# A change to a kernel

A Trainium2 kernel in raw Bass. Each change is traced through the code before it is run; then its result is given, and at the end why.

## The inputs

The reference program's inputs, by name, type and shape:

~~~text
x: float32 [12500, 160]
src: int32 [212500]
dst: int32 [212500]
edge_attr_3: float32 [212500, 3]
edge_attr_4: float32 [212500, 4]
edge_attr_64: float32 [212500, 64]
node_vec1: float32 [12500, 1]
L0_gnn_ln1_w0: float32 [64]
L0_gnn_ln1_b0: float32 [64]
L0_gnn_ln1_w1: float32 [32]
L0_gnn_ln2_w0: float32 [64]
L0_gnn_ln2_b0: float32 [64]
L0_gnn_ln2_w1: float32 [32]
L0_gnn_msrc_ws: float32 [64, 64]
L0_gnn_msrc_wv: float32 [32, 32]
L0_gnn_mdst_ws: float32 [64, 64]
L0_gnn_mdst_bs: float32 [64]
L0_gnn_mdst_wv: float32 [32, 32]
L0_gnn_rw1: float32 [64, 64]
L0_gnn_rb1: float32 [64]
L0_gnn_rg1: float32 [64]
L0_gnn_rbe1: float32 [64]
L0_gnn_rw2: float32 [64, 64]
L0_gnn_rb2: float32 [64]
L0_gnn_rg2: float32 [64]
L0_gnn_rbe2: float32 [64]
L0_gnn_rw3: float32 [64, 224]
L0_gnn_roff: float32 [224]
L0_gnn_lin_ws: float32 [96, 128]
L0_gnn_lin_bs: float32 [128]
L0_gnn_lin_wv: float32 [128, 32]
L0_gnn_alpha_dot: float32 [8, 8]
L0_gnn_proj_ws: float32 [64, 64]
L0_gnn_proj_bs: float32 [64]
L0_gnn_proj_wv: float32 [32, 32]
L0_gnn_f1_ws: float32 [64, 192]
L0_gnn_f1_bs: float32 [192]
L0_gnn_f1_wv: float32 [32, 64]
L0_gnn_f2_ws: float32 [128, 64]
L0_gnn_f2_bs: float32 [64]
L0_gnn_f2_wv: float32 [64, 32]
L1_gnn_lin1_ws: float32 [64, 64]
L1_gnn_lin1_wv: float32 [32, 32]
L1_gnn_fc_w1: float32 [64, 64]
L1_gnn_fc_w2: float32 [64, 224]
L1_gnn_sc_ws: float32 [64, 96]
L1_gnn_sc_wv: float32 [32, 32]
L1_gnn_lin2_ws: float32 [96, 96]
L1_gnn_lin2_wv: float32 [128, 32]
~~~

## The kernel

This version passes the check below. Parts that the changes do not touch are left out, as marked.

~~~python
from contextlib import ExitStack
import numpy as np
import concourse.bass as bass
from concourse import mybir
F32 = mybir.dt.float32
I32 = mybir.dt.int32
BF16 = mybir.dt.bfloat16
ALU = mybir.AluOpType
ACT = mybir.ActivationFunctionType
AX = mybir.AxisListType
P = 128
Q = 32
NODES, EDGES = 12500, 212500
S, V, D = 64, 32, 3
VD = V * D
FEAT = S + VD
HEADS = 8
WN = 2 * S + 3 * V
TILES = -(-EDGES // P)
BLOCKS = -(-NODES // P)
UNIT = 4
ITER = 2 * UNIT
ITERS = -(-(TILES + BLOCKS - 1) // ITER)
STEPS = ITERS * ITER
STEP_COLS = -(-(STEPS + 2 * ITER) // P)
TABLE = STEP_COLS * P
NB = 7
NODE_ITERS = BLOCKS // NB
assert NODE_ITERS * NB == BLOCKS
EPS = 1e-5
BIG = 1e30
# ... lines 32 to 38 stand in the diff
PAIR_STEPS = PAIR_ITERS * PAIR_ITER
PAIR_COLS = -(-(PAIR_STEPS + SLOTS * PAIR_ITER) // P)
PAIR_TABLE = PAIR_COLS * P
TABLES = "natural_log_exp_and_others"
SILU_TABLES = "silu_and_others"
KEYED = HEADS + 1
MSG = FEAT + HEADS
CHAN = 2 * S + VD + V + VD
CONV_ROW = S + 4 * V
REC = 6
AGG_A, AGG_B = S + VD + V + P, 2 * P
AGG = AGG_A + AGG_B
CONV_PLANES = (1, 2, 0, 1)
PLANE_AT = (3, 1, 2)
def bc(ap, axis, n):
    a = ap.unsqueeze(axis)
    shape = list(a.shape)
    shape[axis] = n
    return a.broadcast_to(shape)
# ... lines 58 to 62 left out
    def sb(self, name, shape, dt=F32):
        return self.ctx.enter_context(self.nc.sbuf_tensor(f"{self.tag}_{name}", shape, dt))
# ... lines 65 to 72 left out
class Chain:
    def __init__(self, engine, sem, turn=0, per=0):
        self.engine, self.sem, self.base, self.n, self.per = engine, sem, turn * per, 0, per
# ... lines 76 to 102 left out
def phase_steps(nc, tag, tiles, cols, spare, dst_first, dst_last, step_tile, step_block, step_base):
    with ExitStack() as ctx:
# ... lines 105 to 117 left out
        acc = a.sb("acc", [P, 3, cols])
# ... lines 119 to 123 left out
        with nc.Block() as block:
# ... lines 125 to 139 left out
            def _(dve):
# ... lines 141 to 161 left out
                for col in range(cols):
                    for n, what in enumerate((ones, dshift)):
                        c.link(v.scalar_tensor_tensor(junk[:, n, :], start[:, :], sf[:, col:col + 1], what[:, :],
                                                      ALU.is_le, ALU.mult, accum_out=acc[:, n, col:col + 1]))
                    if spare:
                        c.link(v.scalar_tensor_tensor(junk[:, 0, :], start[:, :], sf1[:, col:col + 1], dshift[:, :],
                                                      ALU.is_le, ALU.mult, accum_out=acc[:, 2, col:col + 1]))
                c.link(v.tensor_scalar(tf[:, 0, :], acc[:, 0, :], -1.0, None, ALU.add))
                c.link(v.tensor_tensor(tf[:, 1, :], acc[:, 1, :], sf[:, :], ALU.add))
                c.link(v.tensor_scalar(tf[:, 1, :], tf[:, 1, :], float(BLOCKS), None, ALU.min))
                c.link(v.tensor_scalar(tf[:, 2, :], tf[:, 1, :], float(P), None, ALU.mult))
                if spare:
                    c.link(v.tensor_tensor(acc[:, 2, :], acc[:, 2, :], sf1[:, :], ALU.add))
# ... lines 175 to 208 left out
        cols = slice(b % 4 * P, b % 4 * P + P)
        t.transpose(banks[0:VD, 2 + b // 4, cols], src[:, b, S:FEAT], ident[:, :])
        last = t.transpose(banks[0:S, b // 4, cols], src[:, b, 0:S], ident[:, :])
    return last
def turned(banks, rows, first):
    for n, cols in enumerate((4 * P, (NB - 4) * P)):
# ... lines 215 to 220 left out
def phase_nodes_in(nc, x, w, src_table, dst_feat):
    with ExitStack() as ctx:
        a = Arena(nc, ctx, "nin")
        banks = a.banks()
# ... lines 225 to 246 left out
        with nc.Block() as block:
# ... lines 248 to 252 left out
            def _(sp):
                n = 0
                for dst, src in ((w_s[:, 0:S], w["msrc_ws"]), (w_s[:, S:], w["mdst_ws"]), (bias[:, :], spread(w["mdst_bs"])),
                                 (g_s[:, :], col_of(w["ln1_w0"])), (b_s[:, :], col_of(w["ln1_b0"]))):
                    sp.dma_start(dst, src).then_inc(weights, 16)
# ... lines 258 to 324 left out
def phase_edges(nc, attention, x_table, esT, src_dst, geometry, step_tile, step_block, step_base, w,
# ... lines 326 to 334 left out
    with ExitStack() as ctx:
        a = Arena(nc, ctx, "att" if attention else "conv")
        banks = a.banks()
        BX, BV, BM, BW, BT, BL = 0, 1, 2, 3, 4, 6
        ident, number = a.sb("ident", [P, P]), a.sb("number", [P, P])
        net = [a.sb(f"net{n}", [P, P]) for n in range(layers)]
        mean = a.sb("mean", [P, P])
        w_last = a.sb("w_last", [P, WN])
# ... lines 343 to 355 left out
        hid = [a.sb(f"hid{n}", [P, UNIT * P]) for n in range(layers)]
        idx = [a.sb(f"idx{h}", [P, UNIT, 2], I32) for h in range(2)]
        geo = [a.sb(f"geo{h}", [P, UNIT, g_cols]) for h in range(2)]
        src = [a.sb(f"src{h}", [P, UNIT, FEAT]) for h in range(2)]
        dstf, rel = a.sb("dstf", [P, UNIT]), a.sb("rel", [P, UNIT])
        valid = a.sb("valid", [P, 2, UNIT])
        onehot = [a.sb(f"onehot{h}", [P, UNIT * P]) for h in range(2)]
# ... lines 363 to 384 left out
        (cleared, ident_ready, zeroed, weights, prepared, tables, prep_chain, es_landed, x_done, v_done, sq_done,
# ... lines 386 to 388 left out
         ea_done, u2_done, r2_done, sl_done, ad_done, post_done, agg_done, acc_done, first_ready, sp_passed, pool_passed) = (sem[n] for n in names)
# ... lines 390 to 398 left out
        with nc.Block() as block:
            @block.sync
            def _(sp):
# ... lines 402 to 442 left out
                def load_es(j):
                    for u in range(ITER):
                        t = tile_of(ITER * j + u)
                        sp.dma_start(es[u // UNIT * S:u // UNIT * S + S, u % UNIT * P:u % UNIT * P + P],
                                     esT[bass.ds(t, 1), :, :].rearrange("a r p -> (a r) p")).then_inc(es_landed, 16)
# ... lines 448 to 459 left out
                def store(k, h):
                    hold(sp, sp_passed, (post_done, k + 1))
                    sp.dma_start(messages[:, bass.ds(UNIT * k, UNIT), :], msg[h][:, :, :]).then_inc(msg_stored[h], 16)
                    sp.dma_start(keyed[:, bass.ds(UNIT * k, UNIT), :], key[h][:, :, :]).then_inc(key_stored[h], 16)
# ... lines 464 to 469 left out
                with sp.Fori(0, ITERS) as i:
                    for h in range(2):
# ... lines 472 to 474 left out
                        load_half(k, h, wait_idx, lambda: hold(sp, sp_passed, (prod_done, k - 1)))
# ... lines 476 to 489 left out
            def _(pool):
# ... lines 491 to 506 left out
                with pool.Fori(0, ITERS) as i:
                    for h in range(2):
# ... lines 509 to 511 left out
                        else:
                            pool.wait_ge(prod_done, k - 1)
# ... lines 514 to 517 left out
            def _(pe):
# ... lines 519 to 529 left out
                def turn_onehot(k, h):
                    pe.wait_ge(oh_done, k + 1)
# ... lines 532 to 560 left out
                def turn_channels(k, h):
                    pe.wait_ge(prod_done, k + 1)
# ... lines 563 to 584 left out
                def aggregate(k, h):
                    pe.wait_ge(post_done, k + 1)
                    pe.wait_ge(acc_done, UNIT * k + 1)
                    for pair, bank in enumerate((BM, BV)):
                        for n in range(2):
                            u = 2 * pair + n
                            last = t.matmul(banks[:, bank, n * mcols:n * mcols + mcols], onehot[h][:, u * P:u * P + P],
                                            msg[h][:, u, :], start=True, stop=True)
                        last.then_inc(agg_done, 1)
# ... lines 594 to 626 left out
            def _(act):
# ... lines 628 to 651 left out
                def onehot_out(k, h):
                    act.wait_ge(ohT_done, k + 1)
                    s.activation(onehotT[:, :], banks[:, BT, :], ACT.Copy).then_inc(oht_done, 1)
# ... lines 655 to 666 left out
                def channels_out(k):
                    for c, rows in enumerate((P, P, VD)):
                        act.wait_ge(bt_done, 3 * k + c + 1)
                        s.activation(chT[0:rows, c, :], banks[0:rows, BT + c % 2, :], ACT.Copy).then_inc(bev_done, 1)
                def scalars_out(k, h, i):
# ... lines 672 to 674 left out
                    for pair in range(2):
                        bank = banks[:, BL + pair, :].rearrange("p (u c) -> p u c", u=2)
                        us = slice(2 * pair, 2 * pair + 2)
                        if attention:
                            s.activation(ea[:, us, :], bank[:, :, OUT_S:OUT_S + S], ACT.Exp, scale=-1.0).then_inc(ea_done, 1)
# ... lines 680 to 719 left out
            def _(dve):
# ... lines 721 to 750 left out
                else:
# ... lines 752 to 761 left out
                    v.memset(sums[:, :, :], 0.0).then_inc(acc_done, 1)
                v.memset(rowsum[:, :, :], 0.0).then_inc(prepared, 1)
                def one_hots(k, h, i):
                    dve.wait_ge(idx_landed[h], 16 * UNIT * (i + 1))
                    v.tensor_copy(dstf[:, :], idx[h][:, :, 1]).then_inc(df_done, 1)
                    dve.wait_ge(df_done, k + 1)
                    v.tensor_tensor(rel[:, :], dstf[:, :], base[:, bass.ds(UNIT * k, UNIT)], ALU.subtract).then_inc(rel_done, 1)
                    dve.wait_ge(rel_done, k + 1)
                    for u in range(UNIT):
                        last = v.tensor_scalar(onehot[h][:, u * P:u * P + P], number[:, :], rel[:, u:u + 1], None, ALU.is_equal)
                    last.then_inc(oh_done, 1)
                    if attention:
                        v.tensor_scalar(valid[:, 0, :], rel[:, :], 0.0, None, ALU.is_ge).then_inc(val_done, 1)
                        dve.wait_ge(val_done, 2 * k + 1)
                        v.scalar_tensor_tensor(valid[:, 1, :], rel[:, :], float(P - 1), valid[:, 0, :],
                                               ALU.is_le, ALU.mult).then_inc(val_done, 1)
                        dve.wait_ge(val_done, 2 * k + 2)
                        v.scalar_tensor_tensor(dkey[h][:, :], dstf[:, :], 1.0, valid[:, 1, :],
                                               ALU.add, ALU.mult).then_inc(key_done, 1)
                        dve.wait_ge(geo_landed[h], 16 * UNIT * (i + 1))
                        v.tensor_tensor(gsq[:, :, :], geo[h][:, :, :], geo[h][:, :, :], ALU.mult).then_inc(gsq_done, 1)
                        dve.wait_ge(gsq_done, 2 * k + 1)
                        v.tensor_reduce(glen[h][:, :], gsq[:, :, :], AX.X, ALU.add).then_inc(gsq_done, 1)
                        dve.wait_ge(gsq_done, 2 * k + 2)
                        v.tensor_scalar(glen[h][:, :], glen[h][:, :], 1e-12, None, ALU.add).then_inc(glen_done, 1)
# ... lines 787 to 797 left out
                def endpoints(k, h, i):
                    dve.wait_ge(src_landed[h], 16 * UNIT * (i + 1))
                    if attention:
# ... lines 801 to 805 left out
                        for pair in range(2):
                            dve.wait_ge(m_done, 2 * k + pair + 1)
                            us = slice(2 * pair, 2 * pair + 2)
                            v.tensor_tensor(m[:, us, :], banks[:, BM, 0:2 * FEAT].rearrange("p (u c) -> p u c", u=2),
                                            src[h][:, us, :], ALU.add).then_inc(madd_done, 1)
# ... lines 811 to 817 left out
                def products(k, h):
                    raw = m if attention else src[h]
                    dve.wait_ge(madd_done, (2 if attention else 1) * (k + 1))
                    dve.wait_ge(yx_done, k + 1)
                    mv = raw[:, :, S:FEAT].rearrange("p u (c d) -> p u c d", d=D)
                    y = yx[h]
                    v.tensor_tensor(p0[:, :, :, :], mv, bc(y[:, :, 0:3], 2, V), ALU.mult).then_inc(p_done, 1)
                    v.tensor_tensor(p1[:, :, :, :], mv, bc(y[:, :, 1:4], 2, V), ALU.mult)
                    v.tensor_tensor(p2[:, :, :, :], mv, bc(y[:, :, 2:5], 2, V), ALU.mult).then_inc(p_done, 1)
                    dve.wait_ge(p_done, 2 * k + 2)
                    v.tensor_reduce(dot[:, :, :], p0[:, :, :, :], AX.X, ALU.add).then_inc(dot_done, 1)
                    dve.wait_ge(dot_done, k + 1)
                    for d in range(D):
                        last = v.tensor_tensor(p0[:, :, :, d], p1[:, :, :, (d + 1) % 3], p2[:, :, :, (d + 2) % 3], ALU.subtract)
                    last.then_inc(cross_done, 1)
                def weigh(k, h):
# ... lines 834 to 846 left out
                    v.tensor_tensor(ch[h][:, :, C5:CHAN].rearrange("p u (c d) -> p u c d", d=D), p0[:, :, :, :],
                                    bc(wS[:, :, 2 * S + 2 * V:WN], 3, D), ALU.mult).then_inc(prod_done, 1)
# ... lines 849 to 851 left out
                def finish(k, h):
                    dve.wait_ge(act_post, k + 1)
                    for pair in range(2):
                        bank = banks[:, BL + pair, :].rearrange("p (u c) -> p u c", u=2)
                        us = slice(2 * pair, 2 * pair + 2)
# ... lines 857 to 861 left out
                    for pair in range(2):
                        bank = banks[:, BL + pair, :].rearrange("p (u c) -> p u c", u=2)
                        us = slice(2 * pair, 2 * pair + 2)
# ... lines 865 to 870 left out
                    for pair in range(2):
                        bank = banks[:, BL + pair, :].rearrange("p (u c) -> p u c", u=2)
                        us = slice(2 * pair, 2 * pair + 2)
# ... lines 874 to 877 left out
                    v.tensor_tensor(ea[:, :, :], ra[:, :, :], bc(adot[:, :], 1, UNIT), ALU.mult).then_inc(ad_done, 1)
# ... lines 879 to 881 left out
                def accumulate(k):
                    bs = [dve.value_load(blocks_sb[0:1, bass.ds(UNIT * k + u, 1)], min_val=0, max_val=BLOCKS)
                          for u in range(UNIT)]
                    for u in range(UNIT):
                        if u % 2 == 0:
                            dve.wait_ge(agg_done, 2 * k + u // 2 + 1)
                        at = sums[:, bass.ds(bs[u], 1), :].rearrange("p a f -> p (a f)")
                        dve.wait_ge(acc_done, UNIT * k + u + 1)
                        v.tensor_tensor(at, at, banks[:, (BM, BV)[u // 2], u % 2 * mcols:u % 2 * mcols + mcols],
                                        ALU.add).then_inc(acc_done, 1)
# ... lines 892 to 934 left out
def phase_softmax(nc, keyed):
    L = STEPS
    with ExitStack() as ctx:
        a = Arena(nc, ctx, "smax")
        banks = a.banks()
# ... lines 940 to 954 left out
        with nc.Block() as block:
# ... lines 956 to 971 left out
            def _(dve):
# ... lines 973 to 978 left out
                for turn in range(2):
# ... lines 980 to 989 left out
                    dve.wait_ge(ends_turned, turn + 1)
# ... lines 991 to 994 left out
                    dve.wait_ge(enter_turned, turn + 1)
# ... lines 996 to 1005 left out
            def _(pe):
                t = nc.tensor
                pe.wait_ge(ident_ready, 1)
                for turn in range(2):
                    pe.wait_ge(ends_ready, turn + 1)
# ... lines 1011 to 1013 left out
                    pe.wait_ge(carried, turn + 1)
# ... lines 1015 to 1021 left out
def phase_attend(nc, messages, keyed, step_block, step_base, sums):
    BANK = 3
    with ExitStack() as ctx:
        a = Arena(nc, ctx, "attend")
        banks = a.banks()
        number = a.sb("number", [P, P])
# ... lines 1028 to 1031 left out
        rel = [a.sb(f"rel{h}", [P, ITER]) for h in range(2)]
        onehot = [a.sb(f"onehot{h}", [P, ITER, P]) for h in range(2)]
        wm = [a.sb(f"wm{h}", [P, ITER, MSG]) for h in range(2)]
        (tables, numbered, rel_done, oh_done, wm_done, agg_done, acc_done, sp_passed) = (a.sem(n) for n in (
# ... lines 1036 to 1038 left out
        with nc.Block() as block:
            @block.sync
            def _(sp):
                sp.dma_start(blocks_sb[:, :], row_of(step_block)).then_inc(tables, 16)
                sp.dma_start(base[:, :], spread(step_base)).then_inc(tables, 16)
                def load(j, h):
                    sp.dma_start(msg[h][:, :, :], messages[:, bass.ds(ITER * j, ITER), :]).then_inc(landed[h], 16)
                    sp.dma_start(kd[h][:, :, :], view[:, bass.ds(ITER * j, ITER), :]).then_inc(landed[h], 16)
# ... lines 1047 to 1054 left out
            def _(pool):
# ... lines 1056 to 1058 left out
                def weigh(j, h, i):
                    pool.wait_ge(landed[h], 32 * (i + 1))
                    if not isinstance(j, int):
                        pool.wait_ge(agg_done, j - 1)
# ... lines 1063 to 1075 left out
            def _(pe):
                t = nc.tensor
                def aggregate(j, h):
                    pe.wait_ge(oh_done, j + 1)
                    pe.wait_ge(wm_done, j + 1)
                    if not isinstance(j, int):
                        pe.wait_ge(acc_done, ITER * (j - 1))
                    for u in range(ITER):
                        last = t.matmul(banks[:, 3 * h + u // BANK, u % BANK * MSG:u % BANK * MSG + MSG],
                                        onehot[h][:, u, :], wm[h][:, u, :], start=True, stop=True)
                    last.then_inc(agg_done, 1)
# ... lines 1087 to 1092 left out
            def _(dve):
                v = nc.vector
                def one_hots(j, h, i):
                    dve.wait_ge(landed[h], 32 * (i + 1))
                    if not isinstance(j, int):
                        dve.wait_ge(agg_done, j - 1)
                    v.scalar_tensor_tensor(rel[h][:, :], kd[h][:, :, HEADS], -1.0, base[:, bass.ds(ITER * j, ITER)],
                                           ALU.add, ALU.subtract).then_inc(rel_done, 1)
                    dve.wait_ge(rel_done, j + 1)
                    for u in range(ITER):
                        last = v.tensor_scalar(onehot[h][:, u, :], number[:, :], rel[h][:, u:u + 1], None, ALU.is_equal)
                    last.then_inc(oh_done, 1)
                def accumulate(j, h):
                    dve.wait_ge(agg_done, j + 1)
                    for u in range(ITER):
                        b = dve.value_load(blocks_sb[0:1, bass.ds(ITER * j + u, 1)], min_val=0, max_val=BLOCKS)
                        at = sums[:, bass.ds(b, 1), :].rearrange("p a f -> p (a f)")
                        dve.wait_ge(acc_done, ITER * j + u + 1)
                        v.tensor_tensor(at, at, banks[:, 3 * h + u // BANK, u % BANK * MSG:u % BANK * MSG + MSG],
                                        ALU.add).then_inc(acc_done, 1)
                dve.wait_ge(tables, 32)
                dve.wait_ge(numbered, 1)
                v.memset(sums[:, :, :], 0.0).then_inc(acc_done, 1)
# ... lines 1116 to 1124 left out
def phase_nodes_mid(nc, x, attr, w, w1, sums, x_mid, src_table):
# ... lines 1126 to 1128 left out
    with ExitStack() as ctx:
        a = Arena(nc, ctx, "mid")
        banks = a.banks()
# ... lines 1132 to 1151 left out
        wait = lambda e, n, i: e.wait_ge(sem[n], i + 1)
        def bank3(first, b, n=FEAT):
            return banks[:, (first + b // 3) % 8, b % 3 * n:b % 3 * n + n]
        def groups(first, per=3):
            for g in range(0, NB, per):
                yield (first + g // per) % 8, g, min(per, NB - g)
        with nc.Block() as block:
# ... lines 1159 to 1165 left out
            def _(sp):
                done = q("weights")
                n = 0
                for dst, src in ((proj_s[:, :], w["proj_ws"]), (proj_b[:, :], spread(w["proj_bs"])),
# ... lines 1170 to 1173 left out
                    sp.dma_start(dst, src).then_inc(done, 16)
# ... lines 1175 to 1194 left out
            def _(dve):
# ... lines 1196 to 1199 left out
                with dve.Fori(0, NODE_ITERS) as i:
# ... lines 1201 to 1205 left out
                    v.tensor_copy(at[:, :], attr_sb[:, bass.ds(i * NB, NB)])
                    for lo, hi in ((0, S), (S, FEAT)):
                        last = v.tensor_tensor(xn[:, :, lo:hi].rearrange("p b (n c) -> p b n c", n=HEADS),
                                               su[:, :, lo:hi].rearrange("p b (n c) -> p b n c", n=HEADS),
                                               bc(den[:, :, :], 3, (hi - lo) // HEADS), ALU.mult)
# ... lines 1211 to 1216 left out
                    c.link(v.tensor_tensor(x1[:, :, 0:S], x1[:, :, 0:S], bc(proj_b[:, :], 1, NB), ALU.add))
# ... lines 1218 to 1226 left out
                    v.tensor_tensor(ff[:, :, 0:F1S], ff[:, :, 0:F1S], bc(at[:, :], 2, F1S), ALU.mult).then_inc(q("ffs_done"), 1)
# ... lines 1228 to 1231 left out
                    for b in range(NB):
                        fv = ff[:, b, F1S:].rearrange("p (c d) -> p c d", d=D)
                        last = v.tensor_tensor(fv, fv, bc(eb[:, b, P:F1S], 2, D), ALU.mult)
                    last.then_inc(q("gated"), 1)
                    wait(dve, "mapped2", i)
                    for bank, b, n in groups(6):
                        last = v.tensor_tensor(cs[:, b:b + n, :], banks[:, bank, 0:n * FEAT].rearrange("p (b f) -> p b f", b=n),
                                               bc(at[:, b:b + n], 2, FEAT), ALU.mult)
                    c.link(last)
                    c.link(v.tensor_tensor(out[:, :, 0:S], bc(f2_b[:, :], 1, NB), bc(at[:, :], 2, S), ALU.mult))
# ... lines 1242 to 1246 left out
                    v.tensor_tensor(out[:, :, :], cs[:, :, :], bc(stat[:, 0, :], 2, FEAT), ALU.mult).then_inc(q("xl_done"), 1)
                    wait(dve, "mapped3", i)
                    for bank, b, n in groups(4, 2):
                        last = v.tensor_tensor(ho[:, b:b + n, :], banks[:, bank, 0:n * CONV_ROW].rearrange("p (b f) -> p b f", b=n),
                                               bc(at[:, b:b + n], 2, CONV_ROW), ALU.mult)
# ... lines 1252 to 1254 left out
            def _(act):
                s = nc.scalar
                s.preload_act_table_set(TABLES)
                def copy_out(turned_sem, out_sem, i):
                    wait(act, turned_sem, i)
                    for p, cols in turned(banks, S, 0):
                        s.activation(sT[0:S, cols], p, ACT.Copy)
                    for p, cols in turned(banks, VD, 2):
                        last = s.activation(vT[:, cols], p, ACT.Copy)
                    last.then_inc(q(out_sem), 1)
                act.wait_ge(q("weights"), 16 * W)
                with act.Fori(0, NODE_ITERS) as i:
# ... lines 1267 to 1279 left out
                    for first, dst, rows in ((0, sT, P), (2, vT, VD), (4, v2T, VD)):
                        for p, cols in turned(banks, rows, first):
                            last = s.activation(dst[0:rows, cols], p, ACT.Copy)
# ... lines 1283 to 1288 left out
            def _(pe):
# ... lines 1290 to 1292 left out
                def two_maps(first, per, n, ws, wv, out_sem, done_sem, i):
                    wait(pe, out_sem, i)
                    for b in range(NB):
                        p = banks[:, first + b // per, b % per * n:b % per * n + n]
                        cols = slice(b * P, b * P + P)
# ... lines 1298 to 1300 left out
                with pe.Fori(0, NODE_ITERS) as i:
# ... lines 1302 to 1307 left out
                    for b in range(NB):
                        p = banks[:, (4 + b) % 8, :]
                        cols = slice(b * P, b * P + P)
# ... lines 1311 to 1314 left out
                    for first, lo, hi in ((0, 0, P), (2, F1S, F1S + VD), (4, F1S + VD, F1S + 2 * VD)):
                        for b in range(NB):
                            last = t.transpose(banks[0:hi - lo, first + b // 4, b % 4 * P:b % 4 * P + P], ff[:, b, lo:hi], ident[:, :])
                    last.then_inc(q("turned3"), 1)
                    wait(pe, "out3", i)
                    for b in range(NB):
                        p = bank3(6, b)
                        cols = slice(b * P, b * P + P)
# ... lines 1323 to 1327 left out
                    turn_features(t, banks, out, ident).then_inc(q("turned4"), 1)
                    two_maps(4, 2, CONV_ROW, l1_s, l1_v, "out4", "mapped3", i)
def phase_conv(nc, x_table, record, step_tile, step_block, step_base, w1, agg):
    T = 2 * PAIR_ITER
    BX, BW, BA = 0, 1, 3
    O_5, O_A, O_P = 0, 2 * V, S + 4 * V
    O_1, O_3, O_S2 = O_P, O_P + S, O_P + S + VD
    with ExitStack() as ctx:
        a = Arena(nc, ctx, "conv")
        banks = a.banks()
        number = a.sb("number", [P, P])
        net, w_last = a.sb("net", [P, P]), a.sb("w_last", [P, WN])
        tiles_sb, blocks_sb = a.sb("tiles_sb", [1, PAIR_TABLE], I32), a.sb("blocks_sb", [1, PAIR_TABLE], I32)
        base, keep = a.sb("base", [P, PAIR_TABLE]), a.sb("keep", [P, PAIR_TABLE])
# ... lines 1342 to 1350 stand in the diff
        (zeroed, numbered, tables, weights, scaled_w, prep, x_done, hid_done, w_done, prod_done, agg_done, acc_done,
         oh_done, soh_done, src0_done, dot_done, dst_done, rel_done, p_done, half_done, sp_passed, pool_passed) = (
            a.sem(n) for n in ("zeroed", "numbered", "tables", "weights", "scaled_w", "prep", "x_done", "hid_done",
                               "w_done", "prod_done", "agg_done", "acc_done", "oh_done", "soh_done", "src0_done",
                               "dot_done", "dst_done", "rel_done", "p_done", "half_done", "sp_passed",
                               "pool_passed"))
        dirs, dir_done = a.sb("dirs", [P, T, D]), a.sem("dir_done")
        stored = [a.sem(f"stored{r}") for r in range(RING)]
        rec_landed = [a.sem(f"rec_landed{q}") for q in range(SLOTS)]
        src_landed = [a.sem(f"src_landed{q}") for q in range(SLOTS)]
        es = [q[:, :, 0:P] for q in pair]
        geo = [q[:, :, P:P + 2 * REC].rearrange("p s (u c) -> p s u c", u=2)[:, :, :, 2:REC] for q in pair]
        ends = [q[:, :, P:P + 2 * REC].bitcast(I32).rearrange("p s (u c) -> p s u c", u=2)[:, :, :, 0:2] for q in pair]
        rows = agg.rearrange("(b p) f -> b p f", p=P)
        W = 2 * (1 + 4)
        def turn_of(i, j):
            return i * (BODY // SLOTS) + j // SLOTS
        with nc.Block() as block:
            @block.sync
            def _(sp):
# ... lines 1371 to 1377 left out
                for h in range(2):
                    r = slice(h * S, h * S + S)
                    sp.dma_start(net[r, r], w1["fc_w1"]).then_inc(weights, 16)
                    sp.dma_start(w_last[r, 0:S], fc2[:, S:2 * S]).then_inc(weights, 16)
                    sp.dma_start(w_last[r, S:2 * S], fc2[:, 0:S]).then_inc(weights, 16)
                    sp.dma_start(w_last[r, 2 * S:2 * S + V], fc2[:, 2 * S:2 * S + V]).then_inc(weights, 16)
                    sp.dma_start(w_last[r, 2 * S + V:WN], fc2[:, 2 * S + V:WN]).then_inc(weights, 16)
                sp.wait_ge(tables, 48)
                def load(it, q):
                    _, ts = nc.values_load_multi_w_load_instructions(
                        tiles_sb[0:1, bass.ds(PAIR_ITER * it, PAIR_ITER)], (mybir.EngineType.SP,), min_val=0, max_val=PAIRS - 1)
                    for n in range(PAIR_ITER):
                        sp.dma_start(pair[q][:, n, :], record[bass.ds(ts[n], 1), :, :].rearrange("a p c -> (a p) c"))\
                            .then_inc(rec_landed[q], 16)
                for q in range(SLOTS):
                    load(q, q)
                with sp.Fori(0, PAIR_ITERS // BODY) as i:
                    for j in range(BODY):
                        it, q = BODY * i + j, j % SLOTS
                        hold(sp, sp_passed, (x_done, it + 1), (soh_done, it + 1), (src0_done, it + 1), (dot_done, it + 1),
                             (src_landed[q], 16 * T * (turn_of(i, j) + 1)))
                        load(it + SLOTS, q)
                        _, bs = nc.values_load_multi_w_load_instructions(
                            blocks_sb[0:1, bass.ds(PAIR_ITER * it, PAIR_ITER)], (mybir.EngineType.SP,), min_val=0, max_val=BLOCKS + RING - 1)
                        for n in range(PAIR_ITER):
                            g = PAIR_ITER * it + n
                            hold(sp, sp_passed, (stored[n], 16 * (it + 1)))
                            hold(sp, sp_passed, (acc_done, 4 + 2 * (g + 1)))
                            sp.dma_start(rows[bass.ds(bs[n], 1), :, :].rearrange("a p f -> (a p) f"), acc[n][:, :])\
                                .then_inc(stored[n], 16)
                for q in range(SLOTS):
                    sp.wait_ge(rec_landed[q], 16 * PAIR_ITER * (PAIR_ITERS // SLOTS + 1))
# ... lines 1410 to 1412 left out
            def _(pool):
                g = nc.gpsimd
                g.iota(number[:, :], pattern=[[1, P]], base=0, channel_multiplier=0,
                       allow_small_or_imprecise_dtypes=True).then_inc(numbered, 1)
                g.memset(net[:, :], 0.0).then_inc(zeroed, 1)
                def gather(q, turn):
                    hold(pool, pool_passed, (rec_landed[q], 16 * PAIR_ITER * (turn + 1)))
                    for u in range(T):
                        g.indirect_dma_start(out=src[q][:, u, 0, :], out_offset=None, in_=x_table[:, :],
                                             in_offset=bass.IndirectOffsetOnAxis(ap=ends[q][:, u // 2, u % 2, 0:1], axis=0))\
# ... lines 1423 to 1425 left out
                with pool.Fori(0, PAIR_ITERS // BODY) as i:
                    for j in range(BODY):
                        it = BODY * i + j
                        pool.wait_ge(prod_done, PAIR_ITER * it + 1)
                        gather((j + AHEAD) % SLOTS, turn_of(i, j + AHEAD))
                for q in range(SLOTS):
                    pool.wait_ge(src_landed[q], 16 * T * (PAIR_ITERS // SLOTS + (q < AHEAD)))
            @block.tensor
            def _(pe):
                t = nc.tensor
                def net_map(it, q, turn):
                    pe.wait_ge(rec_landed[q], 16 * PAIR_ITER * (turn + 1))
                    if not isinstance(it, int):
                        pe.wait_ge(hid_done, it)
# ... lines 1440 to 1451 stand in the diff
                    pe.wait_ge(soh_done, it + 1)
# ... lines 1453 to 1468 stand in the diff
                pe.wait_ge(scaled_w, 1)
                net_map(0, 0, 0)
                edge_weights(0, 0, 0, 0)
                with pe.Fori(0, PAIR_ITERS // BODY) as i:
                    for j in range(BODY):
                        it, h = BODY * i + j, j % 2
                        net_map(it + 1, (j + 1) % SLOTS, turn_of(i, j + 1))
                        for n in range(PAIR_ITER):
                            g = PAIR_ITER * it + n
                            if n < PAIR_ITER - 1:
# ... lines 1479 to 1485 stand in the diff
                s.preload_act_table_set(SILU_TABLES)
                def hidden(it, h):
# ... lines 1488 to 1500 stand in the diff
                    act.wait_ge(src_landed[q], 16 * T * (turn + 1))
                    for u in range(T):
                        last = s.activation(src[q][:, u, 1, 0:FEAT], src[q][:, u, 0, 0:FEAT], ACT.Copy,
                                            scale=geo[q][:, u // 2, u % 2, 0:1])
                    last.then_inc(src0_done, 1)
# ... lines 1506 to 1537 stand in the diff
                    v.tensor_tensor(p0[:, :, :, :], src[q][:, :, 0, S:FEAT].rearrange("p u (d c) -> p u d c", d=D),
                                    bc(dirs[:, :, :], 3, V), ALU.mult).then_inc(p_done, 1)
                    dve.wait_ge(p_done, it + 1)
# ... lines 1541 to 1555 stand in the diff
                                    bc(w[:, :, 2 * S:2 * S + V], 2, D),
                                    x[:, :, 1, S:FEAT].rearrange("p u (d c) -> p u d c", d=D), ALU.mult)
                    w5 = bc(w[:, :, 2 * S + 2 * V:WN], 2, 2)
                    for k in range(2):
                        v.tensor_tensor(out[:, :, 4 * V * k:4 * V * k + 2 * V].rearrange("p u (d c) -> p u d c", d=2), w5,
                                        x[:, :, 0, S + 2 * V * k:S + 2 * V * k + 2 * V].rearrange("p u (d c) -> p u d c", d=2),
# ... lines 1562 to 1571 stand in the diff
                                               ALU.mult, ALU.add).then_inc(acc_done, 1)
                dve.sem_inc(prod_done, 1)
                dve.wait_ge(tables, 48)
                v.tensor_tensor(keep[:, 1:], base[:, 1:], base[:, 0:PAIR_TABLE - 1], ALU.is_equal)
                v.memset(keep[:, 0:1], 0.0).then_inc(prep, 1)
                v.memset(acc[RING - 1][:, :], 0.0).then_inc(acc_done, 4)
                dve.wait_ge(weights, 16 * W)
                f = float(S) ** -0.5
                v.tensor_scalar(net[:, :], net[:, :], f, None, ALU.mult)
                v.tensor_scalar(w_last[:, 0:2 * S + V], w_last[:, 0:2 * S + V], f, None, ALU.mult)
                v.tensor_scalar(w_last[:, 2 * S + V:2 * S + 2 * V], w_last[:, 2 * S + V:2 * S + 2 * V], f * 3.0 ** -0.5, None, ALU.mult)
                v.tensor_scalar(w_last[:, 2 * S + 2 * V:WN], w_last[:, 2 * S + 2 * V:WN], f * 2.0 ** -0.5, None, ALU.mult)\
                    .then_inc(scaled_w, 1)
# ... lines 1585 to 1607 stand in the diff
    PARTS = -(-ROW // P)
    WIDTH = [min(P, ROW - k * P) for k in range(PARTS)]
    FIRST = [0, 0, S + V, S + V, 0, S + V]
    with ExitStack() as ctx:
        a = Arena(nc, ctx, "out")
        banks = a.banks()
        ident = a.sb("ident", [P, P])
        big = [a.sb(f"big{k}", [P, M]) for k in range(PARTS)]
        attr_sb = a.sb("attr_sb", [P, BLOCKS])
        row = [a.sb(f"row{h}", [P, NB, ROW]) for h in range(2)]
        yb = [a.sb(f"yb{h}", [P, NB, FEAT]) for h in range(2)]
        cs, sq, x1 = (a.sb(n, [P, NB, FEAT]) for n in ("cs", "sq", "x1"))
        pre, eb = a.sb("pre", [P, NB, M]), a.sb("eb", [P, NB, S + V])
        at = a.sb("at", [P, NB])
        mu, stat, log = a.sb("mu", [P, NB]), a.sb("stat", [P, 2, NB]), a.sb("log", [P, 2, NB])
        turnedT = a.sb("turnedT", [P, PARTS, NB * P])
        names = ("cleared ident_ready zeroed weights scaled chain achain turned_pe turned_sb mapped pre_done exped "
# ... lines 1625 to 1627 left out
        wait = lambda e, n, i: e.wait_ge(sem[n], i + 1)
# ... lines 1629 to 1632 left out
        with nc.Block() as block:
# ... lines 1634 to 1640 left out
            def _(sp):
                done = q("weights")
                def put(at, w, c=None):
                    n = w.shape[0]
                    while n:
                        k, r = at // P, at % P
                        m = min(n, P - r)
                        cols = slice(0, S + V) if c is None else slice(S + V + c, M, D)
# ... lines 1649 to 1687 left out
            def _(pe):
                t = nc.tensor
                def turn(i, h, turn_no):
# ... lines 1691 to 1708 left out
                pe.wait_ge(q("scaled"), 1)
                turn(0, 0, 0)
                with pe.Fori(0, NODE_ITERS // 2 - 1) as i:
                    maps(2 * i)
                    turn(2 * i + 1, 1, i)
                    maps(2 * i + 1)
                    turn(2 * i + 2, 0, i + 1)
                maps(NODE_ITERS - 2)
                turn(NODE_ITERS - 1, 1, NODE_ITERS // 2 - 1)
                maps(NODE_ITERS - 1)
            @block.scalar
            def _(act):
                s = nc.scalar
                s.preload_act_table_set(TABLES)
                def turned_out(i, parts):
                    for c in parts:
                        act.wait_ge(q("turned_pe"), PARTS * i + c + 1)
                        for p, cols in turned(banks, WIDTH[c], c % 2 * 2):
                            last = s.activation(turnedT[0:WIDTH[c], c, cols], p, ACT.Copy)
# ... lines 1728 to 1749 left out
            def _(dve):
# ... lines 1751 to 1758 left out
                v.tensor_scalar(big[5][0:VD, :], big[5][0:VD, :], g_v, None, ALU.mult).then_inc(q("scaled"), 1)
                dve.sem_inc(q("pre_done"), 1)
                def finish(i, h, turn_no):
# ... lines 1762 to 1779 left out
                    v.tensor_tensor(yb[h][:, :, :], cs[:, :, :], bc(stat[:, 0, :], 2, FEAT), ALU.mult).then_inc(q("y_done"), 1)
# ... lines 1781 to 1817 left out
def kernel(**inputs):
# ... lines 1819 to 1826 left out
    src, dst = padded(inputs["src"], E), padded(inputs["dst"], E, NODES)
# ... lines 1828 to 1853 left out
~~~

## The check

Each version is built for the chip and then run in the instruction-level simulator with its race detector on. The run must end, and the outputs must be finite and agree with the reference within bounds. A version can fail by a data race, a semaphore race, a deadlock, NaN or inf, wrong values, a read of memory that it has not written, or a refusal by the build. The simulator fills memory that was never written with NaN and refuses most reads of bytes that still belong to an earlier tile.

## Change 1, to the kernel above

~~~diff
--- before.py
+++ after.py
@@ -32,7 +32,7 @@
 PAIRS = -(-TILES // 2)
 PAIR_ITER = 4
 RING = 4
-SLOTS = 4
+SLOTS = 3
 AHEAD = 2
 BODY = 2 * SLOTS
 PAIR_ITERS = BODY * (-(-(PAIRS + BLOCKS - 1) // (BODY * PAIR_ITER)))
@@ -1342,9 +1342,9 @@
         hid = [a.sb(f"hid{h}", [P, PAIR_ITER * P]) for h in range(2)]
         pair = [a.sb(f"pair{q}", [P, PAIR_ITER, P + 2 * REC]) for q in range(SLOTS)]
         src = [a.sb(f"src{q}", [P, T, 2, CONV_ROW]) for q in range(SLOTS)]
-        dstf, rel, keep4 = a.sb("dstf", [P, T]), a.sb("rel", [P, T]), [a.sb(f"keep4{h}", [P, PAIR_ITER]) for h in range(2)]
-        onehot = [a.sb(f"onehot{h}", [P, T, P]) for h in range(2)]
-        scaled = [a.sb(f"scaled{h}", [P, T, D, P]) for h in range(2)]
+        dstf, rel, keep4 = a.sb("dstf", [P, T]), a.sb("rel", [P, T]), [a.sb(f"keep4{q}", [P, PAIR_ITER]) for q in range(SLOTS)]
+        onehot = [a.sb(f"onehot{q}", [P, T, P]) for q in range(SLOTS)]
+        scaled = [a.sb(f"scaled{q}", [P, T, D, P]) for q in range(SLOTS)]
         p0, dot = a.sb("p0", [P, T, D, V]), [a.sb(f"dot{h}", [P, T, V]) for h in range(2)]
         prod = [a.sb(f"prod{h}", [P, 2, O_S2 + V]) for h in range(2)]
         acc = [a.sb(f"acc{r}", [P, AGG]) for r in range(RING)]
@@ -1440,12 +1440,13 @@
                     t.matmul(banks[:, BX, :], net[:, :], es[q], start=True, stop=True).then_inc(x_done, 1)
                 def edge_weights(g, h, n, it):
                     pe.wait_ge(hid_done, it + 1)
-                    pe.wait_ge(prod_done, g + 1)
-                    cols = slice(n * P, n * P + P)
-                    t.matmul(banks[:, BW, 0:WN], hid[h][0:S, cols], w_last[0:S, :], start=True, stop=True)
-                    t.matmul(banks[:, BW + 1, 0:WN], hid[h][S:P, cols], w_last[S:P, :], start=True, stop=True)\
+                    if not isinstance(g, int):
+                        pe.wait_ge(prod_done, g)
+                    cols, side = slice(n * P, n * P + P), slice(n % 2 * WN, n % 2 * WN + WN)
+                    t.matmul(banks[:, BW, side], hid[h][0:S, cols], w_last[0:S, :], start=True, stop=True)
+                    t.matmul(banks[:, BW + 1, side], hid[h][S:P, cols], w_last[S:P, :], start=True, stop=True)\
                         .then_inc(w_done, 1)
-                def aggregate(g, h, n, it):
+                def aggregate(g, q, n, it):
                     first, second = BA + 2 * (n % 2), BA + 2 * (n % 2) + 1
                     pe.wait_ge(prod_done, g + 2)
                     pe.wait_ge(oh_done, it + 1)
@@ -1453,16 +1454,16 @@
                     pe.wait_ge(acc_done, 2 * g + 2)
                     for u in range(2):
                         p = prod[n % 2][:, u, :]
-                        t.matmul(banks[:, first, 0:AGG_A - P], onehot[h][:, 2 * n + u, :], p[:, O_P:O_S2 + V],
+                        t.matmul(banks[:, first, 0:AGG_A - P], onehot[q][:, 2 * n + u, :], p[:, O_P:O_S2 + V],
                                  start=u == 0, stop=False, skip_group_check=True)
-                        last = t.matmul(banks[:, first, AGG_A - P:AGG_A], scaled[h][:, 2 * n + u, 0, :], p[:, 0:P],
+                        last = t.matmul(banks[:, first, AGG_A - P:AGG_A], scaled[q][:, 2 * n + u, 0, :], p[:, 0:P],
                                         start=False, stop=u == 1, skip_group_check=True)
                     last.then_inc(agg_done, 1)
                     for u in range(2):
                         p = prod[n % 2][:, u, :]
-                        t.matmul(banks[:, second, 0:P], scaled[h][:, 2 * n + u, 1, :], p[:, V:V + P],
+                        t.matmul(banks[:, second, 0:P], scaled[q][:, 2 * n + u, 1, :], p[:, V:V + P],
                                  start=u == 0, stop=False, skip_group_check=True)
-                        last = t.matmul(banks[:, second, P:2 * P], scaled[h][:, 2 * n + u, 2, :], p[:, 2 * V:2 * V + P],
+                        last = t.matmul(banks[:, second, P:2 * P], scaled[q][:, 2 * n + u, 2, :], p[:, 2 * V:2 * V + P],
                                         start=False, stop=u == 1, skip_group_check=True)
                     last.then_inc(agg_done, 1)
                 pe.sem_inc(agg_done, 2)
@@ -1479,7 +1480,7 @@
                                 edge_weights(g + 1, h, n + 1, it)
                             else:
                                 edge_weights(g + 1, 1 - h, 0, it + 1)
-                            aggregate(g, h, n, it)
+                            aggregate(g, j % SLOTS, n, it)
             @block.scalar
             def _(act):
                 s = nc.scalar
@@ -1488,13 +1489,12 @@
                     act.wait_ge(x_done, it + 1)
                     s.activation(hid[h][:, :], banks[:, BX, :], ACT.Silu).then_inc(hid_done, 1)
                 def scale_onehots(it, q):
-                    h = q % 2
                     act.wait_ge(oh_done, it + 1)
                     if not isinstance(it, int):
-                        act.wait_ge(agg_done, 2 + 2 * PAIR_ITER * (it - 1))
+                        act.wait_ge(agg_done, 2 + 2 * PAIR_ITER * (it - SLOTS + 1))
                     for u in range(T):
                         for d in range(D):
-                            last = s.activation(scaled[h][:, u, d, :], onehot[h][:, u, :], ACT.Copy,
+                            last = s.activation(scaled[q][:, u, d, :], onehot[q][:, u, :], ACT.Copy,
                                                 scale=geo[q][:, u // 2, u % 2, PLANE_AT[d]:PLANE_AT[d] + 1])
                     last.then_inc(soh_done, 1)
                 def scale_sources(it, q, turn):
@@ -1506,32 +1506,33 @@
                 hidden(0, 0)
                 scale_onehots(0, 0)
                 scale_sources(0, 0, 0)
+                scale_onehots(1, 1)
                 with act.Fori(0, PAIR_ITERS // BODY) as i:
                     for j in range(BODY):
-                        it, h, coming = BODY * i + j, j % 2, (j + 1) % SLOTS
-                        hidden(it + 1, 1 - h)
-                        scale_onehots(it + 1, coming)
-                        scale_sources(it + 1, coming, turn_of(i, j + 1))
+                        it = BODY * i + j
+                        hidden(it + 1, (j + 1) % 2)
+                        scale_sources(it + 1, (j + 1) % SLOTS, turn_of(i, j + 1))
+                        scale_onehots(it + 2, (j + 2) % SLOTS)
             @block.vector
             def _(dve):
                 v = nc.vector
                 def one_hots(it, q, turn):
-                    h = q % 2
                     dve.wait_ge(rec_landed[q], 16 * PAIR_ITER * (turn + 1))
                     if not isinstance(it, int):
-                        dve.wait_ge(agg_done, 2 + 2 * PAIR_ITER * (it - 1))
-                        dve.wait_ge(soh_done, it)
-                        dve.wait_ge(acc_done, 4 + 2 * PAIR_ITER * (it - 1))
-                    v.tensor_copy(keep4[h][:, :], keep[:, bass.ds(PAIR_ITER * it, PAIR_ITER)])
+                        dve.wait_ge(agg_done, 2 + 2 * PAIR_ITER * (it - SLOTS + 1))
+                        dve.wait_ge(acc_done, 4 + 2 * PAIR_ITER * (it - SLOTS + 1))
+                        dve.wait_ge(oh_done, it)
+                    elif it > 0:
+                        dve.wait_ge(oh_done, it)
+                    v.tensor_copy(keep4[q][:, :], keep[:, bass.ds(PAIR_ITER * it, PAIR_ITER)])
                     v.tensor_copy(dstf[:, :].rearrange("p (s u) -> p s u", u=2), ends[q][:, :, :, 1]).then_inc(dst_done, 1)
                     dve.wait_ge(dst_done, it + 1)
                     v.tensor_tensor(rel[:, :].rearrange("p (s u) -> p s u", u=2), dstf[:, :].rearrange("p (s u) -> p s u", u=2),
                                     bc(base[:, bass.ds(PAIR_ITER * it, PAIR_ITER)], 2, 2), ALU.subtract).then_inc(rel_done, 1)
                     dve.wait_ge(rel_done, it + 1)
-                    v.tensor_tensor(onehot[h][:, :, :], bc(number[:, :], 1, T), bc(rel[:, :], 2, P), ALU.is_equal)\
+                    v.tensor_tensor(onehot[q][:, :, :], bc(number[:, :], 1, T), bc(rel[:, :], 2, P), ALU.is_equal)\
                         .then_inc(oh_done, 1)
-                def dots(it, q, turn):
-                    h = q % 2
+                def dots(it, q, h, turn):
                     dve.wait_ge(src_landed[q], 16 * T * (turn + 1))
                     v.tensor_copy(dirs[:, :, :].rearrange("p (s u) c -> p s u c", u=2), geo[q][:, :, :, 1:1 + D]).then_inc(dir_done, 1)
                     dve.wait_ge(dir_done, it + 1)
@@ -1541,15 +1542,14 @@
                     v.tensor_tensor(dot[h][:, :, :], p0[:, :, 0, :], p0[:, :, 1, :], ALU.add).then_inc(half_done, 1)
                     dve.wait_ge(half_done, it + 1)
                     v.tensor_tensor(dot[h][:, :, :], dot[h][:, :, :], p0[:, :, 2, :], ALU.add).then_inc(dot_done, 1)
-                def products(g, q, n, it):
-                    h = q % 2
+                def products(g, q, h, n, it):
                     dve.wait_ge(w_done, g + 1)
                     if not isinstance(g, int):
                         dve.wait_ge(agg_done, 2 + 2 * (g - 1))
                     dve.wait_ge(src0_done, it + 1)
                     dve.wait_ge(dot_done, it + 1)
                     us = slice(2 * n, 2 * n + 2)
-                    w, x, out = banks[:, BW:BW + 2, :], src[q][:, us, :, :], prod[n % 2]
+                    w, x, out = banks[:, BW:BW + 2, n % 2 * WN:n % 2 * WN + WN], src[q][:, us, :, :], prod[n % 2]
                     v.tensor_tensor(out[:, :, O_A:O_A + 2 * P].rearrange("p u (k c) -> p u k c", k=2)[:, :, :, 0:S],
                                     w[:, :, 0:2 * S].rearrange("p u (k c) -> p u k c", k=2), x[:, :, :, 0:S], ALU.mult)
                     v.tensor_tensor(out[:, :, O_3:O_3 + VD].rearrange("p u (d c) -> p u d c", d=D),
@@ -1562,10 +1562,10 @@
                                         ALU.mult)
                     v.tensor_tensor(out[:, :, O_S2:O_S2 + V], w[:, :, 2 * S + V:2 * S + 2 * V], dot[h][:, us, :], ALU.mult)\
                         .then_inc(prod_done, 1)
-                def accumulate(g, h, n, it):
+                def accumulate(g, q, n, it):
                     dve.wait_ge(stored[n], 16 * (it + 1))
                     dve.wait_ge(acc_done, 4 + 2 * g)
-                    old, new, k = acc[(n - 1) % RING], acc[n], keep4[h][:, n:n + 1]
+                    old, new, k = acc[(n - 1) % RING], acc[n], keep4[q][:, n:n + 1]
                     for part, (lo, hi) in enumerate(((0, AGG_A), (AGG_A, AGG))):
                         dve.wait_ge(agg_done, 2 + 2 * g + part + 1)
                         v.scalar_tensor_tensor(new[:, lo:hi], old[:, lo:hi], k, banks[:, BA + 2 * (n % 2) + part, 0:hi - lo],
@@ -1585,23 +1585,24 @@
                 dve.wait_ge(prep, 1)
                 dve.wait_ge(numbered, 1)
                 one_hots(0, 0, 0)
-                dots(0, 0, 0)
-                products(0, 0, 0, 0)
+                dots(0, 0, 0, 0)
+                products(0, 0, 0, 0, 0)
+                one_hots(1, 1, 0)
                 with dve.Fori(0, PAIR_ITERS // BODY) as i:
                     for j in range(BODY):
-                        it, h, q = BODY * i + j, j % 2, j % SLOTS
+                        it, q, h = BODY * i + j, j % SLOTS, j % 2
                         coming, turn = (j + 1) % SLOTS, turn_of(i, j + 1)
                         for n in range(PAIR_ITER):
                             g = PAIR_ITER * it + n
                             if n < PAIR_ITER - 1:
-                                products(g + 1, q, n + 1, it)
+                                products(g + 1, q, h, n + 1, it)
                             else:
-                                products(g + 1, coming, 0, it + 1)
+                                products(g + 1, coming, 1 - h, 0, it + 1)
+                            accumulate(g, q, n, it)
                             if n == 0:
-                                one_hots(it + 1, coming, turn)
-                            accumulate(g, h, n, it)
-                            if n == 2:
-                                dots(it + 1, coming, turn)
+                                one_hots(it + 2, (j + 2) % SLOTS, turn_of(i, j + 2))
+                            if n == 1:
+                                dots(it + 1, coming, 1 - h, turn)
 def phase_nodes_out(nc, x_mid, attr, w1, agg, y):
     M = S + V + VD
     ROW = AGG + FEAT
~~~

### Trace

1. Hunks in order.
- `SLOTS` 4→3, so `BODY` 8→6, and `PAIR_ITERS` and the table sizes follow.
- `keep4`, `onehot` and `scaled` get `SLOTS` copies instead of 2.
- `edge_weights`: the `prod_done` threshold falls from g+1 to g and is skipped for an int g. The output goes to `side`, columns n%2*WN, of banks BW and BW+1.
- `aggregate` indexes `onehot` and `scaled` by q.
- `scale_onehots` runs two iterations ahead, with a new `agg_done` threshold.
- `one_hots` runs two ahead. Its `soh_done` wait goes and an `oh_done` wait arrives.
- `dots` and `products` take h separately, and `products` reads the `n%2` side.
- `accumulate` uses `keep4[q]`. The DVE loop order changes.

2. Counts. TILES=1661, PAIRS=831 and BLOCKS=98, giving 928 pair steps. 928/24 rounds up to 39, so PAIR_ITERS=234 and there are 39 trips of 6. PAIR_STEPS=936, plus 12 is 948, so PAIR_COLS=8 and the table is 1024. The furthest `one_hots` is it=235, which reads `keep` up to 944. That is inside. `turn_of(i,j)` = 2i + j//3; it=235 is i=38, j=7, turn 78, slot 1. `j % 2` stays consistent across trips, since BODY=6 is even.

3. Space. `scaled` +12288 bytes, `onehot` +4096, `keep4` +16, `src` −12288 (8·2·192·4), `pair` −2240. Net growth is about 1.9 KB, and the printed conv buffers total about 136 KB. Space is no concern.

4. Does refilling `pair[q]` overtake a reader? `load(it+3,q)` holds x_done, soh_done, src0_done and dot_done at it+1, plus src_landed. The readers are `net_map`, `scale_onehots`, `scale_sources`, the `dirs` copy and the gather indices. The read of `ends` in `one_hots` precedes oh_done, which precedes soh_done. All are covered. Final wait: 78+1=79 loads per slot, equal to `PAIR_ITERS // SLOTS + 1`.

5. Does `gather` overwrite live `src`? At body it the pool fills slot (it+2)%3, the slot of it-1, after `prod_done >= 4*it+1`. The initial 1 plus products 0..4it-1 gives exactly that value, so iteration it-1 has finished. `products` had waited src0_done and dot_done, so the ACT write and the `dots` read are done too. Closed.

6. Do `onehot`, `scaled` and `keep4` survive? `one_hots(it+2)` reuses slot it-1 and waits `agg_done >= 2+8*it`, meaning every aggregate through g=4it-1. Those aggregates had waited `soh_done` for it-1, so the removed `soh_done` wait is implied. `keep4` is covered by `acc_done >= 4+8*it`. The shared `rel` and `dstf` are covered by `oh_done >= it+2`, the previous call. `scale_onehots(it+2)` has the same `agg_done` bound. For the prologue `one_hots(1,1,0)`, the elif waits oh_done 1.

7. Deadlock? In the prologue, ACT does `scale_sources(0)` before `scale_onehots(1)`, so DVE passes `products(0)` and issues `one_hots(1)`. In body it, `one_hots(it+2)` needs load(it+2), which SP issued in body it-1 once iteration it-1 was consumed. The SP stores ahead of it belong to it-2, already accumulated. ACT does `hidden(it+1)` and `scale_sources(it+1)` before waiting for that one-hot. `aggregate(4it)` needs soh_done it+1, supplied in ACT body it-2 or the prologue. `dots(it+1)` at n=1 precedes `products` of it+1. No cycle appears in trips 0, 1 or later.

8. `hid` reuse: `hidden(it+1)` waits x_done it+2. That matmul follows the edge weights of it-1 on PE, and the Trainium skill (TensorE page) states matmuls complete in program order. Closed.

9. Bytes of the weight banks. WN=224; the sides are columns 0..223 and 224..447, inside 512 fp32. `edge_weights(g+1)` shares its side with g-1 and waits `prod_done >= g+1`, meaning products through g-1 are done. The first loop call, g+1=1, needs 1, given by `dve.sem_inc(prod_done, 1)`. The bytes are safe. `start=True` clears written bits across the bank, but neither side accumulates later.

10. Is the bank safe as well? Both sides lie in the same banks 1 and 2, on all 128 partitions. The PE order is edge_weights(g), aggregate(g-1), edge_weights(g+1), aggregate(g). Take g=1:
- `edge_weights(1)` raises w_done to 2.
- DVE may start `products(1)` with `w_done >= 2` and `agg_done >= 2`, reading columns 224..447 of banks 1 and 2.
- PE runs `aggregate(0)`, which waits `prod_done >= 2` (products 0), oh_done 1, soh_done 1 and `acc_done >= 2`. None concerns products 1.
- PE then issues `edge_weights(2)`: `hid_done >= 1` and `prod_done >= 2` are both already met. It writes columns 0..223 of banks 1 and 2.

Nothing orders `edge_weights(2)` against `products(1)`. `products(1)` is several DVE instructions, so an overlap is realistic.

11. Is another ordering hidden? `accumulate(0)` comes after `products(1)` on DVE, but `edge_weights(2)` does not wait on its `acc_done`. `aggregate(1)` has the first wait for products 1, and it comes after the write. For a middle g the picture is the same: the matmul g+1 needs only products g-1. The old threshold, g+1 for weights g, closed this.

12. The rule: the Trainium skill (PSUM page) says a TensorE write and a VectorE read of one bank and quadrant at once is a collision, even with disjoint columns, and that guarding goes by bank. The aggregate results keep to that, with separate banks `BA + 2*(n%2)` per parity. The weights no longer do.

13. Weighing: slots, thresholds, tail and byte ranges hold. The one fault is in banks 1 and 2: the PE write of weights g+1 beside the DVE read of weights g, unordered from the first loop trip. The forecast is a bank-conflict report. The doubt is whether the detector treats disjoint columns of one bank as a conflict.

Verdict before the run: it fails with a data race (chance of passing: 22 in 100).

### Result

The version failed with a data race.

~~~text
PsumBankConflict: PSUM bank conflict (core 0): DVE READ(conv_banks) and the earlier PE WRITE(conv_banks) both use PSUM bank 1, partitions 0-31, and nothing orders them: the earlier instruction is PE instruction #24187 and engine DVE is only synchronized with PE instructions through #24185.
Prior Instruction I-5751 :  PE Matmult wait:S[conv_prod_done]>=R[PE_tmp_5748] out=[dt.float32@conv_banks_set+736:[[4096, 128], [1, 224]]] in=[dt.float32@conv_w_last_set:[[224, 64], [1, 224]], dt.float32@conv_hid0_set+128:[[512, 64], [1, 128]]] start_tensor_calc=True stop_tensor_calc=True tile_size=(64, 128) tile_position=(0, 0) 
Current Instruction I-6715 : DVE TensorTensor wait:S[conv_dot_done]>=1 out=[dt.float32@conv_prod0_set+64:[[768, 128], [384, 2], [128, 2], [1, 64]]] in=[dt.float32@conv_banks_set+512:[[4096, 128], [512, 2], [1, 128]], dt.float32@conv_src0_set:[[3072, 128], [192, 4], [1, 64]]] op=AluOpType.mult 
~~~

## Trying a fix

Steps 10 and 13 found it. The DVE read at +512, waiting `dot_done` >= 1, is `products(0)` on side 0; PE #24187 at +736 writes side 1 of bank 1 for weights 1. DVE is synchronized only through #24185. Each parity needs its own bank.

~~~diff
--- before.py
+++ after.py
@@ -1443,7 +1443,9 @@
                     if not isinstance(g, int):
                         pe.wait_ge(prod_done, g)
-                    cols, side = slice(n * P, n * P + P), slice(n % 2 * WN, n % 2 * WN + WN)
-                    t.matmul(banks[:, BW, side], hid[h][0:S, cols], w_last[0:S, :], start=True, stop=True)
-                    t.matmul(banks[:, BW + 1, side], hid[h][S:P, cols], w_last[S:P, :], start=True, stop=True)\
+                    cols, bank = slice(n * P, n * P + P), BW + n % 2
+                    t.matmul(banks[:, bank, 0:WN], hid[h][0:S, cols], w_last[0:S, :], start=True, stop=True)\
+                        .then_inc(w_done, 1)
+                    pe.wait_ge(w_done, 2 * g + 1)
+                    t.matmul(banks[:, bank, WN:2 * WN], hid[h][S:P, cols], w_last[S:P, :], start=True, stop=True)\
                         .then_inc(w_done, 1)
                 def aggregate(g, q, n, it):
@@ -1544,5 +1546,5 @@
                     v.tensor_tensor(dot[h][:, :, :], dot[h][:, :, :], p0[:, :, 2, :], ALU.add).then_inc(dot_done, 1)
                 def products(g, q, h, n, it):
-                    dve.wait_ge(w_done, g + 1)
+                    dve.wait_ge(w_done, 2 * g + 2)
                     if not isinstance(g, int):
                         dve.wait_ge(agg_done, 2 + 2 * (g - 1))
@@ -1550,5 +1552,6 @@
                     dve.wait_ge(dot_done, it + 1)
                     us = slice(2 * n, 2 * n + 2)
-                    w, x, out = banks[:, BW:BW + 2, n % 2 * WN:n % 2 * WN + WN], src[q][:, us, :, :], prod[n % 2]
+                    w = banks[:, BW + n % 2, 0:2 * WN].rearrange("p (u c) -> p u c", u=2)
+                    x, out = src[q][:, us, :, :], prod[n % 2]
                     v.tensor_tensor(out[:, :, O_A:O_A + 2 * P].rearrange("p u (k c) -> p u k c", k=2)[:, :, :, 0:S],
                                     w[:, :, 0:2 * S].rearrange("p u (k c) -> p u k c", k=2), x[:, :, :, 0:S], ALU.mult)
~~~

Weights g+1 now use the other bank, and weights g+2 wait for products g before reusing one. Both halves need 448 of 512 columns. Their row tiles share a bank, so the second matmul waits for the first; `w_done` therefore counts 2g+2 for products g. The doubled count and the reshaped read are the new risks. Slot and one-hot thresholds were traced sound, but this early report may have hidden a later fault. Chance of passing: 85 in 100.

The patched version passed the check.

The pass confirms that a bank per parity, reused only after `prod_done` reports its reader finished, cures the conflict; the patched version was not run on a chip. The lowered threshold, the slots and the earlier one-hots stay. A bank per parity is needed only to keep that threshold: the old wait, g+1 for weights g, would also order the accesses, with both sides in one bank. Given up is the overlap of the two weight matmuls of one unit, which now share a bank across two row tiles; no run tested the wait between them alone.

## Why change 1 failed

The rule is on the Trainium skill's PSUM page: a TensorE write and a VectorE read must be ordered per bank and quadrant, not per address. Before the change, `pe.wait_ge(prod_done, g + 1)` held weights g until products g-1 had finished reading. A run on a chip could go wrong too: the page records `PSUM_COLLISION` and wrong data for colliding reads when the accesses overlap in time.

The trace in hindsight. Steps 10 and 12 decided it: step 10 finds no order between the next weights' write and the current read, and step 12 supplies the bank rule. Step 10 works the pair `edge_weights(2)` and `products(1)`. The run met the same fault one unit earlier, where the only product-side guard is the initial increment that step 9 had counted. The result settles the doubt in step 13: the detector does treat disjoint columns of one bank as a conflict. The slot, gather and threshold reasoning in steps 4 to 7 agrees with the patched version, which keeps those changes and the new DVE order. The 136 KB in step 3 holds for the buffers printed; some setup lines are left out.

To carry over. When a change splits a PSUM bank into column halves to double-buffer a matmul output and lowers the reader-done threshold by one, check that the write into one half and the other engine's read of the other half are still ordered, one way or the other, since ordering goes by bank and quadrant.
